# A change to a kernel

A Trainium2 kernel in raw Bass. Each change is traced through the code before it is run; then its result is given, and at the end why.

## The inputs

From the reference program:

~~~python
kernel_name = 'mk_conv_preact_d4_conv_nchw256_r4_1f32fe'
~~~

The reference program's inputs, by name, type and shape:

~~~text
x: float32 [16, 64, 16, 16]
L0_conv_pre_w: float32 [64, 64]
L0_conv_pre_b: float32 [64]
L0_conv_pre_gn_g: float32 [64]
L0_conv_pre_gn_b: float32 [64]
L0_conv_sp_w1: float32 [64, 16]
L0_conv_sp_b1: float32 [16]
L0_conv_sp_w2: float32 [16, 16]
L0_conv_sp_b2: float32 [16]
L0_conv_alpha_w: float32 [16, 24]
L0_conv_alpha_b: float32 [24]
L0_conv_mu_w: float32 [16, 24]
L0_conv_mu_b: float32 [24]
L0_conv_sigma_w: float32 [16, 24]
L0_conv_sigma_b: float32 [24]
L0_conv_mix_w: float32 [16, 24]
L0_conv_mix_b: float32 [24]
L0_conv_gate_w: float32 [16, 4]
L0_conv_gate_b: float32 [4]
L0_conv_post_w: float32 [64, 64]
L0_conv_post_b: float32 [64]
L0_conv_post_gn_g: float32 [64]
L0_conv_post_gn_b: float32 [64]
L1_conv_W_in: float32 [296, 64]
L1_conv_conv_w: float32 [160, 1, 3, 3]
L1_conv_conv_b: float32 [160]
L1_conv_dt_bias: float32 [8]
L1_conv_A_log: float32 [8]
L1_conv_D: float32 [8]
L1_conv_ln_g: float32 [128]
L1_conv_ln_b: float32 [128]
L1_conv_W_out: float32 [64, 128]
L2_conv_Wq: float32 [64, 64]
L2_conv_bq: float32 [64]
L2_conv_Wk: float32 [64, 64]
L2_conv_bk: float32 [64]
L2_conv_Wv: float32 [64, 64]
L2_conv_bv: float32 [64]
L2_conv_Wo: float32 [64, 64]
L2_conv_bo: float32 [64]
L3_conv_weight: float32 [64, 64, 3, 3]
L3_conv_bias: float32 [64]
L3_conv_off_w: float32 [18, 64, 3, 3]
L3_conv_off_b: float32 [18]
L3_conv_mask_w: float32 [9, 64, 3, 3]
L3_conv_mask_b: float32 [9]
~~~

## The kernel

This version passes the check below. Parts that the changes do not touch are left out, as marked.

~~~python
from contextlib import ExitStack
import numpy as np
import concourse.bass as bass
from concourse import mybir
F32 = mybir.dt.float32
BF16 = mybir.dt.bfloat16
ALU = mybir.AluOpType
ACT = mybir.ActivationFunctionType
AX = mybir.AxisListType
B, C, H, W = 16, 64, 16, 16
N = H * W
P = 128
NP = B // 2
# ... lines 14 to 17 left out
HP, WP = H + 2, W + 2
W3 = 3
NH2, HD2 = 8, 8
NQ = B // 4
WEIGHED = (2, 3, 4, 5, 6, 7)
ONES_PAIR = 1.0019378662109375
def ds(start, size):
    return bass.ds(start, size)
def from_turn(n, first):
    return not isinstance(n, int) or n >= first
# ... lines 28 to 36 left out
    def sb(self, name, shape, dt=F32):
        return self.ctx.enter_context(self.nc.sbuf_tensor(f"{self.name}_{name}", shape, dt))
# ... lines 39 to 42 left out
    def sems(self, names):
        return [self.sem(n) for n in names.split()]
class Steps:
    def __init__(self, eng, sem, n=0):
        self.eng, self.sem, self.n = eng, sem, n
    def __call__(self, ins):
        ins.then_inc(self.sem, 1)
        self.n += 1
        self.eng.wait_ge(self.sem, self.n)
    def free(self, ins):
        ins.then_inc(self.sem, 1)
        self.n += 1
    def settle(self):
        self.eng.wait_ge(self.sem, self.n)
class NormSignals:
    def __init__(self, mem):
        self.own, self.stats_ready, self.mean_ready, self.sp_ready, self.spread_ready, self.var_ready, self.sd_ready = (
            mem.sems("norm_own norm_stats norm_mean norm_sp norm_spread norm_var norm_sd"))
        self.norms = self.own_steps = 0
        self.x_bn, self.x_stats = mem.sb("x_bn", [P, NP, 6]), mem.sem("x_stats")
class GroupNorm:
    def __init__(self, mem, signals, name, avg, mean, spread, of_x=0):
        self.signals = signals
# ... lines 66 to 70 left out
        self.d, self.sp, self.var, self.sd, self.scale, self.shift = (
            mem.sb(f"{name}_{n}", [P, NP]) for n in ("d", "sp", "var", "sd", "scale", "shift"))
    def vector(self, dve, source=None, bias=None, gamma=None, beta=None):
        on, turn = self.signals, self.turn
        step = Steps(dve, on.own, on.own_steps)
# ... lines 76 to 104 left out
        on.own_steps = step.n
    def tensor(self, pe):
        on, turn = self.signals, self.turn
# ... lines 108 to 111 left out
    def scalar(self, act):
        on, turn = self.signals, self.turn
        act.wait_ge(on.var_ready, turn)
        act.activation(self.sd[:], self.sp[:], ACT.Sqrt).then_inc(on.sd_ready, 1)
class Weights:
    def __init__(self, m, ins):
        shapes = [
            dict(w_pre=[P, P], avg8=[P, P], l0_vec=[P, 6], w_s1=[P, 32], b_s1=[32, 1], w_s2=[32, P], b_s2=[P, 1],
                 same_group=[P, P], w_par=[P, NPAR], b_par=[P, NPAR], w_post=[P, P]),
# ... lines 121 to 127 stand in the diff
        cw = self.tile["conv_w"] = m.sb("conv_w", [P, 6, DI + 32])
        self.loads[1] += [(cw[C * e:C * e + C, 3 * k:3 * k + 3, :], ins["conv_w"][min(2 * k + e, 2):min(2 * k + e, 2) + 1].broadcast_to([C, 3, DI + 32]))
                          for k, e in ((0, 0), (0, 1), (1, 0), (1, 1))]
# ... lines 131 to 136 left out
    def named(self, names):
        return [self.tile[n] for n in names.split()]
def layer0(nc, ins, signals, weights, x, avg2, stacks):
    with Memory(nc, "L0") as m:
        w_pre, w_post, avg8, same_group, w_s1, w_s2, w_par, b_par, b_s1, b_s2, vec = weights.named(
            "w_pre w_post avg8 same_group w_s1 w_s2 w_par b_par b_s1 b_s2 l0_vec")
        xn, z = m.sb("xn", [P, NP, N]), m.sb("z", [P, NP, N])
# ... lines 144 to 151 left out
        gn_1 = GroupNorm(m, signals, "gn_1", avg8, y2[:, 0, 0:NP], y2[:, 2, 0:NP])
        gn_2 = GroupNorm(m, signals, "gn_2", avg8, y1[:, 0, 0:NP], y1[:, 2, 0:NP])
# ... lines 154 to 162 stand in the diff
        with nc.Block() as block:
            @block.gpsimd
# ... lines 165 to 186 left out
            def _(dve):
# ... lines 188 to 192 left out
                for p in range(NP):
                    dve.tensor_scalar(xn[:, p, :], x[:, p, :], gn_x.scale[:, p:p + 1], gn_x.shift[:, p:p + 1],
                                      ALU.mult, ALU.add).then_inc(xn_ready, 1)
                def y1_pair(p):
                    if p % 2 == 0:
                        dve.wait_ge(y1_ready, p // 2 + 1)
                    return y1[:, p, :]
# ... lines 200 to 206 stand in the diff
                dve.wait_ge(par_ready, 1)
                step(dve.tensor_tensor(par[:], par_ps, b_par[:, :].unsqueeze(1).broadcast_to([P, NP, NPAR]), ALU.add))
# ... lines 209 to 229 left out
                step(dve.tensor_tensor(c0[:], alpha[:], mix[:], ALU.mult))
                step(dve.tensor_tensor(c1[:], alpha[:], c0[:], ALU.subtract))
# ... lines 232 to 237 stand in the diff
                        dve.wait_ge(t_ready, k + 1)
                        for j in range(NB):
                            dve.tensor_scalar(poly[:, q, j, :], z[:, ds(k, 1), :], zc1[:, ds(k, 1), j], zc0[:, ds(k, 1), j],
                                              ALU.mult, ALU.add).then_inc(poly_ready, 1)
# ... lines 242 to 321 left out
def send_stack(eng, e, xpad_ready, stack_in, xpad, stack):
    for g in range(NQ):
        eng.wait_ge(xpad_ready, 2 * g + 2)
        src = xpad[:, 2 * g:2 * g + 2, :]
        dst = stack[:, 4 * g:4 * g + 4, :].rearrange("p (n e) s -> p n e s", e=2)
        eng.dma_start(dst[0:C, :, e, :], src[C * e:C * e + C]).then_inc(stack_in[g], 16)
        eng.dma_start(dst[C:P, :, e, 0:(HP - 1) * WP], src[C * e:C * e + C, :, WP:HP * WP]).then_inc(stack_in[g], 16)
def image(stack, b, n=1):
    return stack[:, ds(b, n), :].rearrange("p n (r c) -> p n r c", c=WP)
def tap(stack, b, g, n=1):
# ... lines 332 to 341 left out
def layer1(nc, ins, signals, weights, x, avg2):
    with Memory(nc, "L1") as m:
        w_in, cw, w_z, w_dt, w_out, w_out2, ident, center, ones, quarter, vec = weights.named(
# ... lines 345 to 347 left out
        xpad, stack = m.sb("xpad", [P, NP, HP * WP]), m.sb("stack", [P, B, HP * WP])
        xs, zs, bc = m.sb("xs", [P, 4, N]), m.sb("zs", [P, 4, N]), m.sb("bc", [P, NQ, N])
# ... lines 350 to 367 stand in the diff
                sp.wait_ge(edge_ready, 2)
                send_stack(sp, 0, xpad_ready, stack_in, xpad, stack)
# ... lines 370 to 375 left out
            def _(dve):
                gn.vector(dve)
                dve.wait_ge(edge_ready, 3)
                for p in range(NP):
                    dst = xpad[:, p, :].rearrange("p (r c) -> p r c", c=WP)[:, 1:1 + H, 1:1 + W]
                    dve.tensor_scalar(dst, x[:, p, :].rearrange("p (r c) -> p r c", c=W), gn.scale[:, p:p + 1], gn.shift[:, p:p + 1],
                                      ALU.mult, ALU.add).then_inc(xpad_ready, 1)
                weights.wait(dve, 1)
                dve.tensor_tensor(w_tap[:], cw[:], w_in[:, :].unsqueeze(1).broadcast_to([P, 6, DI + 32]), ALU.mult).then_inc(tap_ready, 1)
                dve.tensor_scalar(w_g[:], w_out[:], vec[:, 3:4], None, ALU.mult).then_inc(g_ready, 1)
# ... lines 386 to 392 stand in the diff
                dve.sem_inc(dt_v, 1)
                dve.wait_ge(dt_ln, 1)
                step(dve.scalar_tensor_tensor(out=da[:], in0=dt[:], scalar=0.0, in1=da[:], op0=ALU.max, op1=ALU.add))
                step(dve.tensor_scalar(da[:], da[:], a_exp[:], None, ALU.mult))
                dve.sem_inc(dt_v, 1)
                dve.wait_ge(da_tps, 1)
                step(dve.tensor_copy(da_t[:].rearrange("p q h j k -> p (q h j) k"), t_ps[:].rearrange("p a j (e k) -> p (a j e) k", k=32)[:, :, 0:NH1]))
# ... lines 400 to 413 stand in the diff
                    dve.wait_ge(added, q + 1)
                    for h in range(2):
                        dve.bn_stats(signals.x_bn[:, ds(2 * q + h, 1), :].rearrange("p i s -> p (i s)"),
                                     x[:, ds(2 * q + h, 1), :].rearrange("p i s -> p (i s)")).then_inc(signals.x_stats, 1)
# ... lines 418 to 455 left out
            def _(act):
# ... lines 457 to 461 left out
                act.wait_ge(dt_v, 1)
                act.activation(dt_e[:], dt_e[:], ACT.Exp).then_inc(dt_exp, 1)
                act.wait_ge(dt_exp, 1)
                act.wait_ge(act_own, 1)
                act.activation(da[:], dt_e[:], ACT.Ln, bias=1.0).then_inc(dt_ln, 1)
# ... lines 467 to 474 stand in the diff
                    act.activation(xs[:], xs_ps[:], ACT.Silu, bias=vec[:, 0:1]).then_inc(acts_ready, 1)
                    act.wait_ge(conv_ready, 2 * q + 2)
# ... lines 477 to 585 left out
def layer2(nc, ins, signals, weights, x, avg2, stacks):
    SLOTS = 8
# ... lines 588 to 596 left out
    with Memory(nc, "L2") as m:
        w_q, w_k, w_v, ident, w_o, b_v, vec = weights.named("w_q w_k w_v ident w_o b_v l2_vec")
        xn = m.sb("xn", [P, NP, N])
        parts = m.sb("parts", [P, 4, 2, 3, 2 * N], BF16)
# ... lines 601 to 603 left out
        full, rest = (e[:, 4 * k:4 * k + 4].rearrange("p (g s) n -> p g s n", s=2) for k in range(2))
        mx, m_neg, m_parts = m.sb("mx", [P, 2, 2, 8]), m.sb("m_neg", [8, 2, N]), m.sb("m_parts", [8, 2, 2, N], BF16)
        ctx, ctx_r, ctx_n, ctx_c = m.sb("ctx", [P, 2, 2, N]), m.sb("ctx_r", [P, 16]), m.sb("ctx_n", [P, 2, 2, 4 * HD2]), m.sb("ctx_c", [P, P])
        ring, ctx_ps, a_ps = m.ps("ring", [P, 6, 2 * N]), m.ps("ctx_ps", [P, 2 * N]), m.ps("a_ps", [P, 2 * N])
# ... lines 608 to 615 stand in the diff
         ctx_copied, o_ready, o_added, v_x_ready, norm_own, passed) = m.sems(
            "max_ps max_read mx_turned m_read m_hi m_ready m_stacked s_ready e_ready ev_done ctx_ready ctx_turned ctx_normed ctx_back "
            "ctx_copied o_ready o_added v_x_ready norm_own passed")
        def store_parts(eng, g):
            for s in range(2):
                eng.wait_ge(parts_ready, 2 * g + s + 1)
                for b in range(2):
                    dst = scratch[s][g].rearrange("t e d p b n -> b (e d p) t n")[b]
                    eng.dma_start(dst, parts[C * b:C * b + C, g, s]).then_inc(stored[2 * g + s], 16)
        def load_stacks(eng, g, s, slots=(0, 6)):
            eng.wait_ge(stacks.filled, 2 * g + 2)
            eng.wait_ge(stored[2 * g + s], 32)
            for slot, part in list(enumerate(((0, 0, 0, 1, 1, 2), (0, 1, 2, 0, 1, 0))[s]))[slots[0]:slots[1]]:
                src = scratch[s][g, part].rearrange("e d p b n -> (e d) (p b n)")
                dst = (q_st, k_st)[s][slot:P:SLOTS, g]
                eng.dma_start(dst.rearrange("r p b n s -> r (p b n s)"), src).then_inc(stacked[g], 16)
        with nc.Block() as block:
            @block.sync
            def _(sp):
                sp.sem_inc(m_stacked, 128)
                def send_maxima(i, j):
# ... lines 637 to 639 left out
                    for h in range(2):
                        for t in range(2):
                            row = C * h + SLOTS * t + TOP
                            dst = q_st[row:row + 1, ds(i, 1), :, b, j // 2, :].rearrange("t i p s -> t (i p) s")
# ... lines 644 to 682 left out
            def _(dve):
                gn.vector(dve)
# ... lines 685 to 691 stand in the diff
                        if g > 1:
# ... lines 693 to 698 stand in the diff
                                      ring[:, 2 * h:2 * h + 2].rearrange("p a (t c) -> p (a t) c", c=P),
                                      b_v[:, :].unsqueeze(1).broadcast_to([P, 8, P]), ALU.add).then_inc(v_all_ready, 1)
# ... lines 701 to 707 left out
                def normalize(n):
                    dve.wait_ge(ctx_turned, n + 1)
                    if n:
                        dve.wait_ge(ctx_back, n)
                    cols = a_ps[:, :].rearrange("p (g q j k) -> p (g q) j k", g=2, q=2, j=4)
                    dve.reciprocal(ctx_r[:].rearrange("p (a j) -> p a j", j=4), cols[:, :, :, HD2]).then_inc(norm_own, 1)
                    dve.wait_ge(norm_own, n + 1)
                    for q in range(2):
                        dve.tensor_tensor(ctx_n[:, q].rearrange("p g (j d) -> p g j d", d=HD2), cols[:, q::2, :, 0:HD2],
                                                 ctx_r[:].rearrange("p (g q j) -> p g q j", g=2, q=2)[:, :, q, :].unsqueeze(3).broadcast_to([P, 2, 4, HD2]),
                                                 ALU.mult).then_inc(ctx_normed, 1)
                def add(n):
# ... lines 720 to 879 left out
def layer3(nc, ins, signals, weights, x, avg2):
    KK = 9
    TN = KK * N
    TW = KK * C // 3
# ... lines 884 to 1014 stand in the diff
                    u, q = KK * n + t, (n + t) % 2
                    more = n < NP - 1
# ... lines 1017 to 1023 left out
                def add(n):
# ... lines 1025 to 1027 left out
                for n in range(NP):
                    more = n < NP - 1
# ... lines 1030 to 1035 left out
                            add(n - 1)
                add(NP - 1)
            @block.scalar
# ... lines 1039 to 1065 stand in the diff
                    act.activation(parts[:, 1, cut], rest[:, j % 2], ACT.Copy).then_inc(mid_ready, 1)
                def take_cols(v, c):
                    act.wait_ge(col_ready, c + 1)
                    if v > 2:
                        act.wait_ge(s_ready, v)
                    act.activation(cols[:, v % 3], col_ps[:, c % 2], ACT.Copy).then_inc(col_read, 1)
                def take_t(b, c, k):
                    act.wait_ge(col_ready, c + 1)
                    act.activation(t_sb[:, b, k // 3, ds(KK * C + k % 3 * TW, TW)], col_ps[:, c % 2, 0:TW], ACT.Copy).then_inc(col_read, 1)
                def norm(n):
                    act.wait_ge(col_ready, 15 * n - 23)
# ... lines 1077 to 1086 stand in the diff
                    more = n < NP - 1
                    for t in range(KK):
                        c = 8 + 15 * n + col_step(t, more)
# ... lines 1090 to 1096 left out
                        if n < NP - 2 and h < len(hat_steps):
                            hat_step, j = hat_steps[h]
                            hat_step(n // 2 + 1, j)
                        if t == KK - 1 and n < NP - 2:
                            norm(n + 2)
            @block.tensor
# ... lines 1103 to 1109 stand in the diff
                            mm = pe.matmul(off_ps(g)[32 * j:32 * j + 32], w_off[:, k, :], tap(stack, 4 * g + j, k), start=(k == 0), stop=False)
# ... lines 1111 to 1116 stand in the diff
                        pe.wait_ge(first_read, w)
                    if from_turn(c, 2):
                        pe.wait_ge(col_read, c - 1)
                    for e, out in ((0, acc[:, b, N:N + TW]), (1, col_ps[:, c % 2, 0:TW])):
                        rows = slice(C * e, C * e + C)
                        mm = pe.matmul(out, xn[rows, b, k // 3 * P:(k // 3 + 1) * P], w_all[rows, k % 3 * TW:(k % 3 + 1) * TW],
                                       start=True, stop=True)
                        mm.then_inc((first_ready, col_ready)[e], 1)
                def spread_rows(v):
                    n, t = divmod(v, KK)
                    pe.wait_ge(s_ready, v + 1)
                    for h in range(2):
                        mm = pe.matmul(row_ps[:, v % 2, h], sel[0:3 * H, h], hats[0:3 * H, n % 2, :, t * N:(t + 1) * N], start=True, stop=True)
                    mm.then_inc(row_ready, 1)
# ... lines 1131 to 1137 stand in the diff
                def samples(n, b, t):
                    u, q = KK * n + t, (b + t) % 2
                    pe.wait_ge(s_ready, u + 3)
                    if t == 0:
                        pe.wait_ge(added, n + 1)
                        pe.wait_ge(col_read, 15 * n + 7 if n else 6)
                        pe.wait_ge(first_read, 6 * n + 6)
                    for h in range(2):
                        for e in range(2):
                            mm = pe.matmul(acc[C * e:C * e + C, b, 0:N], t_sb[:, b, h, (KK * e + t) * C:(KK * e + t + 1) * C],
# ... lines 1148 to 1161 stand in the diff
                        v, c = KK * n + t, 8 + 15 * n + col_step(t, more)
                        if v + 1 < KK * NP:
# ... lines 1164 to 1175 left out
def program(nc, ins, out, layers=4):
    Memory.semaphores = ExitStack()
    with Memory.semaphores, Memory(nc, "all") as m:
        x, avg2 = m.sb("x", [P, NP, N]), m.sb("avg2", [P, P])
        x_out = m.sem("x_out")
        signals = NormSignals(m)
        weights = Weights(m, ins)
# ... lines 1183 to 1201 left out
def lay_out(a):
# ... lines 1203 to 1242 left out
    w_off = np.zeros((2, C, 2, W3, 32), f)
# ... lines 1244 to 1246 left out
    t["w_all"] = np.tile(a["L3_conv_weight"].transpose(1, 2, 3, 0).reshape(C, -1), (2, 1))
    bias = np.concatenate([a["L3_conv_off_b"][0::2], a["L3_conv_off_b"][1::2], a["L3_conv_mask_b"]])
    t["l3_vec"] = np.stack([np.tile(np.pad(bias, (0, 32 - 27)), 4), -(part % C // 4).astype(f), np.tile(a["L3_conv_bias"], 2)], 1)
    k, r = np.divmod(part, 3)
    col = part[None, :]
# ... lines 1252 to 1257 stand in the diff
    w_grid = np.zeros((P, 32), f)
    w_grid[0, :9], w_grid[1, 9:18], w_grid[2, :18] = 1, 1, np.concatenate([tap_y, tap_x]) - 1
# ... lines 1260 to 1262 left out
def kernel(**inputs):
# ... lines 1264 to 1267 left out
    for name, a in lay_out({k: np.asarray(v) for k, v in inputs.items()}).items():
        a = np.ascontiguousarray(a)
        arrays[f"in_{name}"] = a
        ins[name] = nc.dram_tensor(f"in_{name}", a.shape, mybir.dt.from_np(a.dtype), kind="ExternalInput").ap()
# ... lines 1272 to 1275 left out
~~~

## The check

Each version is built for the chip and then run in the instruction-level simulator with its race detector on. The run must end, and the outputs must be finite and agree with the reference within bounds. A version can fail by a data race, a semaphore race, a deadlock, NaN or inf, wrong values, a read of memory that it has not written, or a refusal by the build. The simulator fills memory that was never written with NaN and refuses most reads of bytes that still belong to an earlier tile.

## Change 1, to the kernel above

~~~diff
--- before.py
+++ after.py
@@ -121,7 +121,7 @@
             dict(w_in=[P, DI + 32], w_z=[P, DI], w_dt=[P, 32], w_out=[P, C], w_out2=[P, P], ident=[P, P], center=[P, P],
                  ones=[P, C], quarter=[P, 4], l1_vec=[P, 7]),
             dict(w_q=[P, P], w_k=[P, P], w_v=[P, P], w_o=[P, 2, C], b_v=[P, P], l2_vec=[P, 3]),
-            dict(w_off=[P, 6, 32], w_all=[P, W3 * W3 * C], sel=[P, 3, P], grid=[P, N], w_grid=[P, 32], l3_vec=[P, 3])]
+            dict(w_off=[P, 6, 32], w_all=[P, W3 * W3 * C], sel=[P, 3, P], grid=[P, N], w_grid=[P, 32], to_places=[P, 6, P + C], l3_vec=[P, 3])]
         self.loaded = m.sems("loaded0 loaded1 loaded2 loaded3")
         self.tile = {name: m.sb(name, shape) for layer in shapes for name, shape in layer.items()}
         self.loads = [[(self.tile[name][:], ins[name]) for name in layer] for layer in shapes]
@@ -154,9 +154,9 @@
         s1, s2 = y2[0:32, 4, 0:NP], y2[:, 6, 0:NP]
         par_ps = y2[:, 4, 0:NP * NPAR].rearrange("p (n k) -> p n k", n=NP)
         avg_in, *x_in = m.sems("avg_in x_in0 x_in1")
-        (own, xn_ready, y1_ready, norm1_ready, z_ready, s1_ready, h1_ready, s2_ready, h2_ready, h2_w_ready,
+        (xn_ready, y1_ready, norm1_ready, z_ready, s1_ready, h1_ready, s2_ready, h2_ready, h2_w_ready,
          par_ready, exp_in, exp_out, coef_ready) = m.sems(
-            "own xn_ready y1_ready norm1_ready z_ready s1_ready h1_ready s2_ready h2_ready h2_w_ready "
+            "xn_ready y1_ready norm1_ready z_ready s1_ready h1_ready s2_ready h2_ready h2_w_ready "
             "par_ready exp_in exp_out coef_ready")
         (uu_ready, e_ready, poly_ready, t_ready, t_used, norm2_ready, out_ready, added, odd_added) = m.sems(
             "uu_ready e_ready poly_ready t_ready t_used norm2_ready out_ready added odd_added")
@@ -200,7 +200,7 @@
                 weights.wait(dve, 0)
                 gn_1.vector(dve, y1_pair, vec[:, 0:1], vec[:, 1:2], vec[:, 2:3])
                 dve.sem_inc(norm1_ready, 1)
-                step = Steps(dve, own)
+                step = Steps(dve, signals.own, signals.own_steps)
                 dve.wait_ge(h2_ready, 1)
                 dve.tensor_tensor(h2_w[:], w_par[:, :].unsqueeze(1).broadcast_to([P, NP, NPAR]),
                                   h2[:, :].unsqueeze(2).broadcast_to([P, NP, NPAR]), ALU.mult).then_inc(h2_w_ready, 1)
@@ -232,6 +232,7 @@
                 step(dve.tensor_tensor(zc1[:], c1[:], inv[:], ALU.mult))
                 step(dve.tensor_tensor(zc0[:], c1[:], minus_mu[:], ALU.mult))
                 step(dve.tensor_tensor(zc0[:], zc0[:], c0[:], ALU.add))
+                signals.own_steps = step.n
                 with dve.Fori(0, NP // 2) as i:
                     for q in range(2):
                         k = 2 * i + q
@@ -350,18 +351,18 @@
         b_t, bt_all, da_t, v = m.sb("b_t", [P, 2, 4, 32]), m.sb("bt_all", [P, NQ, 2, 4, DS1]), m.sb("da_t", [P, NQ, 2, 4, NH1]), m.sb("v", [P, 2, 4, DI])
         kv, y, sq = m.sb("kv", [P, 4, DI]), m.sb("y", [P, 4, N]), m.sb("sq", [P, 4, N])
         dt, dt_e, da = zs, y, sq
-        o, var, sd = m.sb("o", [P, 2, N]), m.sb("var", [P, 2, N]), m.sb("sd", [P, 2, N])
+        o, var, lnvar, sd = (m.sb(n, [P, 2, N]) for n in ("o", "var", "lnvar", "sd"))
         xs_ps, z_ps, bc_ps = m.ps("xs_ps", [P, 4, N]), m.ps("z_ps", [P, 4, N]), m.ps("bc_ps", [P, NP])
         t_ps, k_ps = m.ps("t_ps", [P, 2, 4, DI]), m.ps("k_ps", [P, 2, N])
         gn = GroupNorm(m, signals, "gn", avg2, k_ps[:, 0, 0:NP], bc_ps[:], of_x=2)
         t_y = t_ps[:, :, :, :].rearrange("p h j d -> p (h j d)").rearrange("p (j n) -> p j n", n=N)
-        (own, edge_ready, xpad_ready, tap_ready, g_ready, cen_ps, cen_ready, dt_ps, dt_v, dt_exp, dt_ln, act_own, da_tps, bc_conv, bc_ready) = m.sems(
-            "own edge_ready xpad_ready tap_ready g_ready cen_ps cen_ready dt_ps dt_v dt_exp dt_ln act_own da_tps bc_conv bc_ready")
+        (edge_ready, xpad_ready, tap_ready, g_ready, cen_ps, cen_ready, dt_ps, dt_v, dt_exp, dt_ln, act_own, da_tps, bc_conv, bc_ready) = m.sems(
+            "edge_ready xpad_ready tap_ready g_ready cen_ps cen_ready dt_ps dt_v dt_exp dt_ln act_own da_tps bc_conv bc_ready")
         stack_in = m.sems("stack_in0 stack_in1 stack_in2 stack_in3")
         (conv_ready, acts_ready, bt_ready, xt_ready, bt_copied, v_ready, kv_ps, kv_ready, y_ps, y_own, y_ready, cen_y, sq_ready, o_ready,
          var_ready, o_copied) = m.sems(
             "conv_ready acts_ready bt_ready xt_ready bt_copied v_ready kv_ps kv_ready y_ps y_own y_ready cen_y sq_ready o_ready var_ready o_copied")
-        added, scaled, sd_ready = m.sems("added scaled sd_ready")
+        added, scaled, sd_ready, ln_ready = m.sems("added scaled sd_ready ln_ready")
         with nc.Block() as block:
             @block.sync
             def _(sp):
@@ -386,7 +387,7 @@
                 dve.wait_ge(cen_ps, 2)
                 dve.tensor_copy(w_cen[:], k_ps[:, 0, 0:C]).then_inc(cen_ready, 1)
                 dve.tensor_copy(b_out[:], k_ps[:, 0, C:C + 1]).then_inc(cen_ready, 1)
-                step = Steps(dve, own)
+                step = Steps(dve, signals.own, signals.own_steps)
                 dve.wait_ge(dt_ps, 16)
                 step(dve.tensor_scalar(dt[:], t_y, vec[:, 5:6], None, ALU.add))
                 step(dve.scalar_tensor_tensor(out=dt_e[:], in0=dt[:], scalar=-1.0, in1=dt[:], op0=ALU.mult, op1=ALU.min))
@@ -400,14 +401,13 @@
                 dve.wait_ge(bt_ready, 1)
                 step(dve.tensor_copy(bt_all[:].rearrange("p q h j k -> p (q h j) k"),
                                      z_ps[:].rearrange("p q (h j k) -> p (q h j) k", h=2, k=32)[:, :, 0:DS1]))
+                signals.own_steps = step.n
                 dve.sem_inc(y_ready, 2)
                 dve.sem_inc(o_copied, 2)
                 def over_deviation(q):
                     dve.wait_ge(sd_ready, q + 1)
-                    dve.reciprocal(sd[:], sd[:]).then_inc(scaled, 1)
-                    dve.wait_ge(scaled, 2 * q + 1)
                     dve.tensor_tensor(sd[:], o[:], sd[:], ALU.mult).then_inc(scaled, 1)
-                    dve.wait_ge(scaled, 2 * q + 2)
+                    dve.wait_ge(scaled, q + 1)
                 def add(q):
                     x_quad = x[:, ds(2 * q, 2), :]
                     dve.scalar_tensor_tensor(out=x_quad, in0=sd[:], scalar=b_out[:], in1=x_quad, op0=ALU.add, op1=ALU.add).then_inc(added, 1)
@@ -467,8 +467,11 @@
                 act.wait_ge(bc_conv, 1)
                 act.activation(bc[:], z_ps[:], ACT.Silu, bias=vec[:, 1:2]).then_inc(bc_ready, 1)
                 def deviation(q):
+                    act.preload_act_table_set("natural_log_exp_and_others")
                     act.wait_ge(o_copied, 2 * q + 4)
-                    act.activation(sd[:], var[:], ACT.Sqrt).then_inc(sd_ready, 1)
+                    act.activation(lnvar[:], var[:], ACT.Ln).then_inc(ln_ready, 1)
+                    act.wait_ge(ln_ready, q + 1)
+                    act.activation(sd[:], lnvar[:], ACT.Exp, scale=-0.5).then_inc(sd_ready, 1)
                 def quad(q, first):
                     act.wait_ge(conv_ready, 2 * q + 1)
                     act.wait_ge(y_ready, 2 * q + 2)
@@ -608,8 +611,8 @@
         k_bank = lambda g: [ring[:, 4], ring[:, 5], ctx_ps[:], a_ps[:]][g]
         gn = GroupNorm(m, signals, "gn", avg2, a_ps[:, 0:NP], ctx_ps[:, 0:NP], of_x=3)
         scratch = [nc.dram_tensor(f"L2_{n}_parts", (NQ, 3, 2, HD2, 4, 2, 2 * N), BF16, kind="Internal").ap() for n in "qk"]
-        (own, xn_ready, q_ps_ready, k_ps_ready, full_ready, hi_ready, mid_ready, parts_ready, v_ps_ready, v_all_ready,
-         pool_own) = m.sems("own xn_ready q_ps_ready k_ps_ready full_ready hi_ready mid_ready parts_ready v_ps_ready v_all_ready pool_own")
+        (xn_ready, q_ps_ready, k_ps_ready, full_ready, hi_ready, mid_ready, parts_ready, v_ps_ready, v_all_ready,
+         pool_own) = m.sems("xn_ready q_ps_ready k_ps_ready full_ready hi_ready mid_ready parts_ready v_ps_ready v_all_ready pool_own")
         stored = m.sems(" ".join(f"stored_{s}{g}" for g in range(NQ) for s in "qk"))
         stacked = m.sems("stacked0 stacked1 stacked2 stacked3")
         (max_ps, max_read, mx_turned, m_read, m_hi, m_ready, m_stacked, s_ready, e_ready, ev_done, ctx_ready, ctx_turned, ctx_normed, ctx_back,
@@ -685,7 +688,7 @@
                 for p in range(NP):
                     dve.tensor_scalar(xn[:, p, :], x[:, p, :], gn.scale[:, p:p + 1], gn.shift[:, p:p + 1],
                                       ALU.mult, ALU.add).then_inc(xn_ready, 1)
-                step = Steps(dve, own)
+                step = Steps(dve, signals.own, signals.own_steps)
                 for g in range(NQ):
                     for s in range(2):
                         dve.wait_ge(hi_ready, 2 * g + s + 1)
@@ -693,6 +696,7 @@
                             dve.wait_ge(parts_ready, 2 * g + s - 3)
                         step(dve.tensor_tensor(rest[:, g % 2, s], full[:, g % 2, s], parts[:, g, s, 0], ALU.subtract))
                         dve.tensor_copy(parts[:, g, s, 1], rest[:, g % 2, s]).then_inc(mid_ready, 1)
+                signals.own_steps = step.n
                 for h in range(2):
                     dve.wait_ge(v_ps_ready, h + 1)
                     dve.tensor_tensor(v_all[:, 4 * h:4 * h + 4].rearrange("p n t e c -> p (n t) (e c)"),
@@ -884,131 +888,168 @@
     CH = 4
     THIRD = TN // 3
     with Memory(nc, "L3") as m:
-        w_off, w_all, sel_f, grid, w_grid, vec = weights.named("w_off w_all sel grid w_grid l3_vec")
+        w_off, w_all, sel_f, grid, w_grid, to_places, vec = weights.named("w_off w_all sel grid w_grid to_places l3_vec")
         sel = m.sb("sel", [P, 3, P], BF16)
         xpad, stack = m.sb("xpad", [P, NP, HP * WP]), m.sb("stack", [P, B, HP * WP])
         off, sig = m.sb("off", [P, NQ, N]), m.sb("sig", [P, NQ, N])
-        hat, mask = m.sb("hat", [P, TN]), m.sb("mask", [C, TN])
+        hat, mask = m.sb("hat", [P, 2, TN]), m.sb("mask", [C, 2, TN])
         rest, parts = m.sb("rest", [P, 2, THIRD]), m.sb("parts", [P, 3, TN], BF16)
         hats = m.sb("hats", [P, 2, 2, TN], BF16)
         xn, t_sb = m.sb("xn", [P, 2, N]), m.sb("t_sb", [P, 2, 2, 2 * KK * C])
         cols, s = m.sb("cols", [P, 3, 2 * N]), m.sb("s", [P, 2, 2, 2 * N])
         row_ps, col_ps, acc = m.ps("row_ps", [P, 2, 2, 2 * N]), m.ps("col_ps", [P, 2, 2 * N]), m.ps("acc", [P, 2, 2 * N])
-        off_ps = lambda g: row_ps[:, g // 2, g % 2, 0:N]
+        off_ps = lambda g: row_ps[:, (0, 0, 1, 1)[g], (0, 0, 0, 1)[g], 0:N]
+        pos_ps = row_ps[:, 1].rearrange("p h n -> p (h n)")[:, 0:THIRD]
+        mask_ps = (row_ps[0:C, 0, 1, 0:2 * N], acc[0:C, 1, 0:N])
         gn = GroupNorm(m, signals, "gn", avg2, acc[:, 0, 0:NP], acc[:, 1, 0:NP], of_x=4)
         off_dram = nc.dram_tensor("L3_offsets", (B, 3 * KK, N), F32, kind="Internal").ap()
         (edge_ready, xpad_ready, sel_ready, off_conv, off_ready, off_stored, dist_ready, hat_ready, masked, hi_ready,
-         rest_ready, mid_ready, parts_ready, mask_stored) = m.sems(
+         rest_ready, mid_ready, parts_ready, later_stored) = m.sems(
             "edge_ready xpad_ready sel_ready off_conv off_ready off_stored dist_ready hat_ready masked hi_ready "
-            "rest_ready mid_ready parts_ready mask_stored")
+            "rest_ready mid_ready parts_ready later_stored")
         stack_in = m.sems("stack_in0 stack_in1 stack_in2 stack_in3")
         hat_in, mask_in = m.sems("hat_in0 hat_in1 hat_in2"), m.sems("mask_in0 mask_in1 mask_in2")
         hats_in = m.sems("hats_in0 hats_in1")
-        (xn_ready, row_ready, col_ready, col_read, s_ready, s_used, added, first_ready, first_read) = m.sems(
-            "xn_ready row_ready col_ready col_read s_ready s_used added first_ready first_read")
-        def hat_split(eng):
+        (xn_ready, row_ready, col_ready, col_read, s_ready, s_used, added, first_ready, first_read, pos_spread, mask_spread) = m.sems(
+            "xn_ready row_ready col_ready col_read s_ready s_used added first_ready first_read pos_spread mask_spread")
+        by_place = off_dram.rearrange("(g j) r n -> j r g n", j=4)
+        def store_offsets(eng, quads, stored):
+            for j in range(4):
+                eng.dma_start(by_place[j, 0:2 * KK, quads], off[32 * j:32 * j + 2 * KK, quads]).then_inc(stored, 16)
+        def store_masks(eng, quads, stored):
+            for j in range(4):
+                eng.dma_start(by_place[j, 2 * KK:, quads], sig[32 * j + 2 * KK:32 * j + 3 * KK, quads]).then_inc(stored, 16)
+        def load_positions(eng, c, j):
+            taps = slice(KK * j // 3, KK * (j + 1) // 3)
+            for k in range(2):
+                src = off_dram[ds(CH * c, CH), KK * k:KK * k + KK][:, taps].rearrange("u r n -> u (r n)").unsqueeze(0).broadcast_to([H, CH, THIRD])
+                eng.dma_start(hat[C * k:C * k + C, c % 2, THIRD * j:THIRD * j + THIRD], src).then_inc(hat_in[j], 16)
+        def load_masks(eng, c, j):
+            taps = slice(KK * j // 3, KK * (j + 1) // 3)
+            src = off_dram[ds(CH * c, CH), 2 * KK:][:, taps].rearrange("u r n -> u (r n)").unsqueeze(0).broadcast_to([H, CH, THIRD])
+            eng.dma_start(mask[:, c % 2, THIRD * j:THIRD * j + THIRD], src).then_inc(mask_in[j], 16)
+        def send_half(eng, g, e):
+            src = xpad[:, 2 * g:2 * g + 2, :]
+            dst = stack[:, 4 * g:4 * g + 4, :].rearrange("p (n e) s -> p n e s", e=2)
+            eng.dma_start(dst[0:C, :, e, :], src[C * e:C * e + C]).then_inc(stack_in[g], 16)
+            eng.dma_start(dst[C:P, :, e, 0:(HP - 1) * WP], src[C * e:C * e + C, :, WP:HP * WP]).then_inc(stack_in[g], 16)
+        def send_group(eng, g):
+            eng.wait_ge(xpad_ready, 2 * g + 2)
+            for e in range(2):
+                send_half(eng, g, e)
+        def hat_split(eng, first=False):
             def weigh_hat(c, j):
                 cut = slice(THIRD * j, THIRD * j + THIRD)
                 eng.wait_ge(hat_ready, 3 * c + j + 1)
-                eng.wait_ge(mask_in[j], 16 * c + 16)
-                eng.tensor_tensor(hat[0:C, cut], hat[0:C, cut], mask[:, cut], ALU.mult).then_inc(masked, 1)
+                if c == 0 and j < 2:
+                    eng.wait_ge(mask_spread, j + 1)
+                    low, high = slice(THIRD * j, THIRD * j + 2 * N), slice(THIRD * j + 2 * N, THIRD * j + THIRD)
+                    eng.tensor_tensor(hat[0:C, 0, low], hat[0:C, 0, low], mask_ps[0], ALU.mult)
+                    eng.tensor_tensor(hat[0:C, 0, high], hat[0:C, 0, high], mask_ps[1], ALU.mult).then_inc(masked, 1)
+                else:
+                    eng.wait_ge(mask_in[j], 16 * c + (16 if j == 2 else 0))
+                    eng.tensor_tensor(hat[0:C, c % 2, cut], hat[0:C, c % 2, cut], mask[:, c % 2, cut], ALU.mult).then_inc(masked, 1)
             def take_rest(c, j):
                 cut = slice(THIRD * j, THIRD * j + THIRD)
                 if from_turn(3 * c + j, 2):
                     eng.wait_ge(parts_ready, 3 * c + j - 1)
                 eng.wait_ge(hi_ready, 3 * c + j + 1)
-                eng.tensor_tensor(rest[:, j % 2], hat[:, cut], parts[:, 0, cut], ALU.subtract).then_inc(rest_ready, 1)
+                eng.tensor_tensor(rest[:, j % 2], hat[:, c % 2, cut], parts[:, 0, cut], ALU.subtract).then_inc(rest_ready, 1)
             def take_last(c, j):
                 cut = slice(THIRD * j, THIRD * j + THIRD)
                 eng.wait_ge(mid_ready, 3 * c + j + 1)
                 eng.tensor_tensor(parts[:, 2, cut], rest[:, j % 2], parts[:, 1, cut], ALU.subtract).then_inc(parts_ready, 1)
+            if first:
+                return ((weigh_hat, 0), (take_rest, 0), (weigh_hat, 1), (take_last, 0), (take_rest, 1), (take_last, 1),
+                        (weigh_hat, 2), (take_rest, 2), (take_last, 2))
             return ((weigh_hat, 0), (weigh_hat, 1), (take_rest, 0), (weigh_hat, 2), (take_rest, 1), (take_last, 0),
                     (take_rest, 2), (take_last, 1), (take_last, 2))
         with nc.Block() as block:
             @block.sync
             def _(sp):
                 sp.wait_ge(edge_ready, 2)
-                send_stack(sp, 0, xpad_ready, stack_in, xpad, stack)
-                by_place = off_dram.rearrange("(g j) r n -> j r g n", j=4)
-                def store_offsets(quads):
-                    for j in range(4):
-                        sp.dma_start(by_place[j, 0:2 * KK, quads], off[32 * j:32 * j + 2 * KK, quads]).then_inc(off_stored, 16)
-                def store_masks(quads):
-                    for j in range(4):
-                        sp.dma_start(by_place[j, 2 * KK:, quads], sig[32 * j + 2 * KK:32 * j + 3 * KK, quads]).then_inc(mask_stored, 16)
-                def load_positions(c, j):
-                    taps = slice(KK * j // 3, KK * (j + 1) // 3)
-                    for k in range(2):
-                        src = off_dram[ds(CH * c, CH), KK * k:KK * k + KK][:, taps].rearrange("u r n -> u (r n)").unsqueeze(0).broadcast_to([H, CH, THIRD])
-                        sp.dma_start(hat[C * k:C * k + C, THIRD * j:THIRD * j + THIRD], src).then_inc(hat_in[j], 16)
-                def load_masks(c, j):
-                    taps = slice(KK * j // 3, KK * (j + 1) // 3)
-                    src = off_dram[ds(CH * c, CH), 2 * KK:][:, taps].rearrange("u r n -> u (r n)").unsqueeze(0).broadcast_to([H, CH, THIRD])
-                    sp.dma_start(mask[:, THIRD * j:THIRD * j + THIRD], src).then_inc(mask_in[j], 16)
-                def send_hats(b):
+                sp.wait_ge(xpad_ready, 2)
+                send_half(sp, 0, 0)
+                send_group(sp, 2)
+                def send_hats(b, taps=slice(0, TN)):
                     for k in range(2):
                         for e in range(2):
                             first = C * k + 2 * b + e
-                            sp.dma_start(hats[C * k:C * k + 3 * H, b, e, :], parts[first:C * k + C:CH]).then_inc(hats_in[b], 16)
-                def next_chunk(i, more):
-                    sp.wait_ge(parts_ready, 3 * i + 6)
+                            sp.dma_start(hats[C * k:C * k + 3 * H, b, e, taps], parts[first:C * k + C:CH, :, taps]).then_inc(hats_in[b], 16)
+                def next_chunk(c):
+                    sp.wait_ge(parts_ready, 3 * c + 3)
                     for b in range(2):
-                        sp.wait_ge(s_used, KK * (2 * i + b) + 10)
+                        sp.wait_ge(s_used, KK * (2 * (c - 1) + b) + 10)
                         send_hats(b)
-                        if more and b == 0:
+                        if c < B // CH - 1 and b == 0:
                             for j in range(3):
-                                load_positions(i + 2, j)
-                                load_masks(i + 2, j)
+                                load_positions(sp, c + 1, j)
+                                load_masks(sp, c + 1, j)
                 sp.wait_ge(off_ready, 1)
-                store_offsets(slice(0, 1))
+                store_offsets(sp, slice(0, 1), off_stored)
                 sp.wait_ge(off_ready, 2)
-                store_masks(slice(0, 1))
-                sp.wait_ge(off_stored, 64)
-                load_positions(0, 0)
-                sp.wait_ge(mask_stored, 64)
-                load_masks(0, 0)
-                for j in range(1, 3):
-                    load_positions(0, j)
-                    load_masks(0, j)
-                sp.wait_ge(off_ready, 2 * NQ)
-                store_offsets(slice(1, NQ))
-                store_masks(slice(1, NQ))
+                store_masks(sp, slice(0, 1), off_stored)
+                sp.wait_ge(off_stored, 128)
+                load_positions(sp, 0, 2)
+                load_masks(sp, 0, 2)
+                sp.wait_ge(parts_ready, 2)
+                send_hats(0, slice(0, 2 * THIRD))
+                sp.wait_ge(later_stored, 128)
+                sp.wait_ge(hat_in[2], 32)
+                sp.wait_ge(mask_in[2], 16)
+                for j in range(3):
+                    load_positions(sp, 1, j)
+                    load_masks(sp, 1, j)
                 sp.wait_ge(parts_ready, 3)
-                send_hats(0)
+                sp.wait_ge(hats_in[0], 64)
+                send_hats(0, slice(2 * THIRD, TN))
                 send_hats(1)
-                sp.wait_ge(off_stored, 128)
-                sp.wait_ge(mask_stored, 128)
-                for j in range(3):
-                    load_positions(1, j)
-                    load_masks(1, j)
-                with sp.Fori(0, B // CH - 2) as i:
-                    next_chunk(i, True)
-                next_chunk(B // CH - 2, False)
+                sp.wait_ge(later_stored, 256)
+                for c in range(1, B // CH):
+                    next_chunk(c)
             @block.gpsimd
             def _(pool):
                 pad_stack(pool, edge_ready, xpad, stack)
-                with pool.Fori(1, B // CH) as c:
+                pool.wait_ge(edge_ready, 2)
+                send_group(pool, 1)
+                send_group(pool, 3)
+                pool.wait_ge(off_ready, 3)
+                store_offsets(pool, slice(1, 2), later_stored)
+                pool.wait_ge(off_ready, 4)
+                store_masks(pool, slice(1, 2), later_stored)
+                pool.wait_ge(off_ready, 2 * NQ)
+                pool.wait_ge(later_stored, 128)
+                store_offsets(pool, slice(2, NQ), later_stored)
+                store_masks(pool, slice(2, NQ), later_stored)
+                for c in range(1, B // CH):
                     for hat_step, j in hat_split(pool):
                         hat_step(c, j)
             @block.vector
             def _(dve):
                 gn.vector(dve)
+                def normalize(n):
+                    dve.tensor_scalar(xn[:, n, :], x[:, n, :], gn.scale[:, n:n + 1], gn.shift[:, n:n + 1], ALU.mult, ALU.add).then_inc(xn_ready, 1)
                 dve.wait_ge(edge_ready, 2)
                 for p in range(NP):
                     dst = xpad[:, p, :].rearrange("p (r c) -> p r c", c=WP)[:, 1:1 + H, 1:1 + W]
                     dve.tensor_scalar(dst, x[:, p, :].rearrange("p (r c) -> p r c", c=W), gn.scale[:, p:p + 1], gn.shift[:, p:p + 1],
                                       ALU.mult, ALU.add).then_inc(xpad_ready, 1)
+                    if p == 1:
+                        normalize(0)
+                normalize(1)
                 weights.wait(dve, 3)
                 dve.tensor_copy(sel[:], sel_f[:]).then_inc(sel_ready, 1)
-                for n in range(2):
-                    dve.tensor_scalar(xn[:, n, :], x[:, n, :], gn.scale[:, n:n + 1], gn.shift[:, n:n + 1], ALU.mult, ALU.add).then_inc(xn_ready, 1)
                 def take_first_image(b, w, k):
                     dve.wait_ge(first_ready, w + 1)
                     dve.tensor_copy(t_sb[:, b, k // 3, ds(k % 3 * TW, TW)], acc[:, b, N:N + TW]).then_inc(first_read, 1)
-                for hat_step, j in hat_split(dve):
+                for k in range(4):
+                    take_first_image(0, k, k)
+                for step, (hat_step, j) in enumerate(hat_split(dve, first=True)):
                     hat_step(0, j)
-                for k in range(6):
-                    take_first_image(0, k, k)
+                    if step == 1:
+                        take_first_image(0, 4, 4)
+                    if step == 6:
+                        take_first_image(0, 5, 5)
                 dve.sem_inc(s_ready, 2)
                 dve.sem_inc(added, 2)
                 def sample(n, t):
@@ -1039,27 +1080,34 @@
             def _(act):
                 gn.scalar(act)
                 act.wait_ge(edge_ready, 2)
-                send_stack(act, 1, xpad_ready, stack_in, xpad, stack)
+                act.wait_ge(xpad_ready, 2)
+                send_half(act, 0, 1)
+                act.preload_act_table_set("sigmoid_and_others")
                 weights.wait(act, 3)
-                for g in range(NQ):
+                def take_offsets(g):
                     act.wait_ge(off_conv, g + 1)
                     act.activation(off[:, g], off_ps(g), ACT.Identity, bias=vec[:, 0:1]).then_inc(off_ready, 1)
                     act.activation(sig[:, g], off_ps(g), ACT.Sigmoid, bias=vec[:, 0:1]).then_inc(off_ready, 1)
                 def take_distance(c, j):
                     cut = slice(THIRD * j, THIRD * j + THIRD)
-                    act.wait_ge(hat_in[j], 32 * c + 32)
-                    act.activation(hat[:, cut], hat[:, cut], ACT.Abs, bias=vec[:, 1:2]).then_inc(dist_ready, 1)
+                    if c == 0 and j < 2:
+                        act.wait_ge(pos_spread, j + 1)
+                        positions = pos_ps
+                    else:
+                        act.wait_ge(hat_in[j], 32 * c + (32 if j == 2 else 0))
+                        positions = hat[:, c % 2, cut]
+                    act.activation(hat[:, c % 2, cut], positions, ACT.Abs, bias=vec[:, 1:2]).then_inc(dist_ready, 1)
                 def make_hat(c, j):
                     cut = slice(THIRD * j, THIRD * j + THIRD)
                     act.wait_ge(dist_ready, 3 * c + j + 1)
-                    act.activation(hat[:, cut], hat[:, cut], ACT.Relu, bias=1.0, scale=-1.0).then_inc(hat_ready, 1)
+                    act.activation(hat[:, c % 2, cut], hat[:, c % 2, cut], ACT.Relu, bias=1.0, scale=-1.0).then_inc(hat_ready, 1)
                 def take_first(c, j):
                     cut = slice(THIRD * j, THIRD * j + THIRD)
                     act.wait_ge(masked, 3 * c + j + 1)
-                    if from_turn(c, 1):
-                        for b in range(2):
-                            act.wait_ge(hats_in[b], 64 * c)
-                    act.activation(parts[:, 0, cut], hat[:, cut], ACT.Copy).then_inc(hi_ready, 1)
+                    if c:
+                        act.wait_ge(hats_in[0], 64 * c + 64)
+                        act.wait_ge(hats_in[1], 64 * c)
+                    act.activation(parts[:, 0, cut], hat[:, c % 2, cut], ACT.Copy).then_inc(hi_ready, 1)
                 def take_second(c, j):
                     cut = slice(THIRD * j, THIRD * j + THIRD)
                     act.wait_ge(rest_ready, 3 * c + j + 1)
@@ -1077,10 +1125,22 @@
                     act.activation(xn[:, n % 2, :], x[:, n, :], ACT.Identity, scale=gn.scale[:, n:n + 1], bias=gn.shift[:, n:n + 1]).then_inc(xn_ready, 1)
                 hat_steps = ((take_distance, 0), (make_hat, 0), (take_distance, 1), (make_hat, 1), (take_first, 0), (take_distance, 2),
                              (make_hat, 2), (take_first, 1), (take_second, 0), (take_first, 2), (take_second, 1), (take_second, 2))
-                for hat_step, j in hat_steps:
+                for k in range(4):
+                    take_t(0, k, k)
+                take_offsets(0)
+                for hat_step, j in ((take_distance, 0), (make_hat, 0), (take_distance, 1), (take_first, 0), (make_hat, 1)):
                     hat_step(0, j)
-                for k in range(6):
-                    take_t(0, k, k)
+                take_t(0, 4, 4)
+                for hat_step, j in ((take_second, 0), (take_first, 1)):
+                    hat_step(0, j)
+                take_offsets(1)
+                for hat_step, j in ((take_second, 1), (take_distance, 2), (make_hat, 2)):
+                    hat_step(0, j)
+                take_offsets(2)
+                take_first(0, 2)
+                take_t(0, 5, 5)
+                take_second(0, 2)
+                take_offsets(3)
                 for t in range(2):
                     take_cols(t, 6 + t)
                 for n in range(NP):
@@ -1103,7 +1163,7 @@
             def _(pe):
                 gn.tensor(pe)
                 weights.wait(pe, 3)
-                for g in range(NQ):
+                def conv_offsets(g):
                     pe.wait_ge(stack_in[g], 64)
                     for k in range(6):
                         for j in range(4):
@@ -1111,6 +1171,14 @@
                     for j in range(4):
                         mm = pe.matmul(off_ps(g)[32 * j:32 * j + 32], w_grid[:], grid[:], start=False, stop=True)
                     mm.then_inc(off_conv, 1)
+                def spread_positions(j):
+                    for t in range(3):
+                        mm = pe.matmul(pos_ps[:, t * N:(t + 1) * N], to_places[:, 3 * j + t, 0:P], off[:, 0], start=True, stop=True)
+                    mm.then_inc(pos_spread, 1)
+                def spread_masks(j):
+                    for t in range(3):
+                        mm = pe.matmul(mask_ps[t // 2][:, t % 2 * N:t % 2 * N + N], to_places[:, 3 * j + t, P:], sig[:, 0], start=True, stop=True)
+                    mm.then_inc(mask_spread, 1)
                 pe.sem_inc(s_used, 2)
                 def weigh(b, w, c, k):
                     if from_turn(w, 1):
@@ -1131,7 +1199,9 @@
                 def spread_cols(v, c):
                     n, t = divmod(v, KK)
                     if t == 0 and n:
-                        pe.wait_ge(hats_in[n % 2], 64 * (n // 2 + 1))
+                        pe.wait_ge(hats_in[n % 2], 64 * (n // 2 + (1 if n % 2 else 2)))
+                    if v == 6:
+                        pe.wait_ge(hats_in[0], 128)
                     pe.wait_ge(col_read, c - 1)
                     pe.matmul(col_ps[:, c % 2], sel[C:C + 3 * H, 2], hats[C:C + 3 * H, n % 2, :, t * N:(t + 1) * N],
                               start=True, stop=True).then_inc(col_ready, 1)
@@ -1148,14 +1218,31 @@
                                            s[:, q, h, e * N:(e + 1) * N], start=(t == 0 and h == 0), stop=(t == KK - 1 and h == 1))
                     mm.then_inc(s_used, 1)
                 pe.wait_ge(xn_ready, 1)
-                for k in range(6):
+                for k in range(4):
                     weigh(0, k, k, k)
-                pe.wait_ge(off_ready, 2 * NQ)
+                conv_offsets(0)
+                weigh(0, 4, 4, 4)
+                pe.wait_ge(off_ready, 1)
+                spread_positions(0)
+                pe.wait_ge(off_ready, 2)
+                spread_masks(0)
+                pe.wait_ge(dist_ready, 1)
+                spread_positions(1)
+                pe.wait_ge(masked, 1)
+                spread_masks(1)
+                conv_offsets(1)
+                pe.wait_ge(dist_ready, 2)
+                conv_offsets(2)
+                weigh(0, 5, 5, 5)
+                conv_offsets(3)
+                pe.wait_ge(off_ready, 4)
+                pe.wait_ge(masked, 2)
                 pe.wait_ge(sel_ready, 1)
                 pe.wait_ge(hats_in[0], 64)
                 spread_cols(0, 6)
                 spread_rows(0)
                 spread_cols(1, 7)
+                pe.wait_ge(off_ready, 2 * NQ)
                 for n in range(NP):
                     more = n < NP - 1
                     for t in range(KK):
@@ -1252,6 +1339,12 @@
     rows = [(part[:, None] < 48) & (k[:, None] == 8 * h + col // W) for h in range(2)]
     k = (part - 64) // 3
     t["sel"] = np.stack(rows + [(part[:, None] >= 64) & (part[:, None] < 112) & (k[:, None] == col % W)], 1).astype(f)
+    to_places = np.zeros((P, 6, P + C), f)
+    for tap_at in range(6):
+        for u in range(4):
+            for kind, first in enumerate((0, C, P)):
+                to_places[32 * u + 9 * kind + tap_at, tap_at, first + u:first + C:4] = 1
+    t["to_places"] = to_places
     tap_y, tap_x = np.divmod(np.arange(9), 3)
     pos_y, pos_x = np.divmod(np.arange(N), W)
     t["grid"] = np.concatenate([np.stack([pos_y, pos_x, np.ones(N)]), np.zeros((P - 3, N))]).astype(f)
~~~

### Trace

1. The hunks in order.
 - Weights: `to_places` [P,6,192], 4608 B per partition, kept for all layers.
 - layer0, layer1, layer2: local `own` goes; `Steps(dve, signals.own, signals.own_steps)`, with the count stored back.
 - layer1: `lnvar`, `ln_ready`; Sqrt plus reciprocal becomes Ln then Exp(-0.5); one `scaled` per turn.
 - layer3: `hat`, `mask` doubled by chunk parity; `off_ps` remapped; `pos_ps`, `mask_ps` new; chunk 0, thirds 0 and 1, spread through PE rather than DRAM; stores and stack sends split over sp, act, pool; `hats` of image pair 0 sent in two pieces; PE, ACT and DVE reordered.
 - lay_out: `to_places` constants.

2. Semaphore count: three `own` go, `ln_ready`, `pos_spread` and `mask_spread` come, and `mask_stored` is renamed `later_stored`. The net is zero.

3. Shared `own`. `GroupNorm.vector` starts at `on.own_steps` and ends with `on.own_steps = step.n`. Each layer's `Steps` starts from that count and writes it back, so the next norm continues monotonically. Only DVE increments in the printed lines. Whether an unseen line uses `step` after the store cannot be seen.

4. layer1. `act.wait_ge(ln_ready, q + 1)` separates Ln from Exp on ACT. Exp(-0.5 ln v) equals 1/sqrt(v), so dropping the reciprocal keeps the value. At q=0 `scaled` reaches 1 and the wait is 1; at q=3 both are 4. `var` is read before `sd_ready`, which now rises later, so any wait on it is stricter. The Trainium skill lists `natural_log_exp_and_others` as holding both functions. The lines that form `var` are left out.

5. Space in layer3: xpad 10368, stack 20736, off and sig 8192, hat and mask 36864, rest 6144, parts 13824, hats 18432, xn 2048, t_sb 18432, cols 6144, s 8192, sel 768, which is 150144 B. x (8192) and roughly 20 KiB of weights leave it well under about 208 KiB. The layer2 total cannot be formed; it grows by 4608 B.

6. `to_places`. Row 32u+9·kind+tap sends to column first+u+4h. So output partition 4h+u receives image u's row, matching `broadcast_to([H, CH, THIRD])`. Kinds 0, 1, 2 are y, x and mask, the order of `bias`. Index 3j+t is the tap of third j. Columns `P:` give 64 mask rows. All 128 rows of `off[:, 0]` and `sig[:, 0]` are written, since each `off_ps` matmul fills 32 rows; no NaN enters the sum.

7. PSUM banks. row_ps is R0..R3; acc is A0, A1. off_ps: R0, R0, R2, R3. pos_ps covers R2 and half of R3; each 256-column matmul stays in one bank. mask_ps: R1 and A1 columns 0..255.
 - weigh(0..4): A0 and col_ps, guarded by `first_read` w and `col_read` c-1.
 - spread_positions(0): R2, R3, fresh. ACT reads after `pos_spread` 1.
 - spread_masks(0): R1, A1; DVE reads after `mask_spread` 1.
 - spread_positions(1) follows `dist_ready` 1, so ACT's read is finished.
 - spread_masks(1) follows `masked` 1.
 - conv_offsets(1) into R0: PE already passed `off_ready` 2, so both ACT reads of R0 are done.
 - conv_offsets(2), (3) into R2, R3 follow `dist_ready` 2.
 - spread_rows(0) into R0, R1 follows `off_ready` 4 and `masked` 2; rows into R2, R3 follow `off_ready` 8.
 Every overwrite has its wait. The spreads all use start=True, stop=True, so clearing `has_written` over a bank loses no open group.

8. Does `masked` cover the first of the two multiplies, which has no increment? Both are on DVE, which the Trainium skill describes as strict FIFO, the next op not starting until the pipe empties. The second does not read the first's output, so the read-after-write hazard does not arise, and the second's increment follows the first. Each has one PSUM input, and all operands start at partition 0.

9. Deadlock trace for chunk 0.
 - DVE copies images 0..3; ACT take_t 0..3; PE conv(0), weigh 4, positions, masks.
 - ACT distance 0, hat 0, distance 1 (`pos_spread` 2, which needs only `dist_ready` 1), then take_first 0 (`masked` 1).
 - DVE take_rest 0, image 4 (`first_ready` 5 already), weigh_hat 1 (`hat_ready` 2, `mask_spread` 2).
 - ACT take_t 4, take_second 0, take_first 1 (`masked` 2), offsets 1 (`off_conv` 2 from conv(1), fed by pool's group 1).
 - DVE last 0, rest 1; ACT second 1, distance 2 (`hat_in[2]` 32), hat 2; DVE weigh_hat 2 needs `mask_in[2]` 16, then image 5.
 - PE weigh 5 needs `first_read` 5 and `col_read` 4, both earlier. ACT offsets 2 needs `off_conv` 3, before weigh 5 on PE. DVE rest 2, ACT take_t 5, second 2, offsets 3 follow. No cycle.

10. sp. Stores reach `off_stored` 128 before loading third 2. After `parts_ready` 2 it sends 1536 columns: four DMAs, 64. `later_stored` 128 comes from pool after `off_ready` 4. Chunk 1 loads into parity 1, then `parts_ready` 3 and the remaining pieces. None of these wait on PE's main loop.

11. Semaphore sharing. The second piece on `hats_in[0]` follows `sp.wait_ge(hats_in[0], 64)`; pool issues quads 2..3 after `later_stored` 128; `hat_in[2]` and `mask_in[2]` are drained before chunk 1. So partial DMA counts cannot mix.

12. Counts. hat_in at c=1: 32, 32, 64, matching 32c plus 32 for j=2. mask_in: 16, 16, 32. PE at n=2 waits 64·3=192 = 128+64; n=6 waits 320 = 128+3·64; n=7 waits 256 = 64·4. take_first c=1 waits 128 and 64, so `parts` is not overwritten while being sent.

13. Is tap 6 read before its piece lands? `if v == 6: pe.wait_ge(hats_in[0], 128)` precedes cols(6). The opening order is cols 0, rows 0, cols 1, and rows run one tap ahead, so rows(6) follows; part of that loop is left out.

14. rest[:,0] is used by turn 2 on DVE and turn 3 on Pool. take_rest turn 3 waits only `parts_ready` 2, but its `hi_ready` 4 needs `hats_in[0]` 128, sent after `parts_ready` 3. Ordered.

15. Double buffering: chunk 2 into hat[:,0] is issued after `parts_ready` 6, chunk 3 into hat[:,1] after 9; prior readers are done. Chunk 2 DRAM rows follow `later_stored` 256. mask[:,0] thirds 0, 1 are unread in chunk 0. Pool takes only c≥1, so it never touches PSUM.

16. Stack sends: group 0 gets 32 from sp and 32 from act, the others 64 from one engine each, after `edge_ready` 2 and the `xpad_ready` waits. normalize(0) precedes PE's `xn_ready` 1.

17. No fault is found. The riskiest access is mask_ps in R1 and A1, reused by spread_rows and samples; `pe.wait_ge(masked, 2)` closes it. Left-out lines and the layer2 space are the remaining doubt. The forecast is a pass.

Verdict before the run: it passes the check (chance of passing: 79 in 100).

### Result

The version passed the check.

## Why change 1 passed

A near version failed with a semaphore race:

~~~text
SemaphoreRace: SP (I-4391) increments semaphore 239:L3_hat_in2 from 32 to 48 and is not ordered after Activation (I-5074)'s wait for it >= 32, which can be met by SP (I-4376) (incremented it to 16), SP (I-4377) (incremented it to 32) and also by SP (I-4377) (incremented it to 32) and this update: on hardware the wait may pass after either.
~~~

From that version to this one:

~~~diff
--- before.py
+++ after.py
@@ -938,5 +938,5 @@
             for e in range(2):
                 send_half(eng, g, e)
-        def hat_split(eng):
+        def hat_split(eng, first=False):
             def weigh_hat(c, j):
                 cut = slice(THIRD * j, THIRD * j + THIRD)
@@ -960,6 +960,9 @@
                 eng.wait_ge(mid_ready, 3 * c + j + 1)
                 eng.tensor_tensor(parts[:, 2, cut], rest[:, j % 2], parts[:, 1, cut], ALU.subtract).then_inc(parts_ready, 1)
-            return ((weigh_hat, 0), (take_rest, 0), (weigh_hat, 1), (take_last, 0), (take_rest, 1), (take_last, 1),
-                    (weigh_hat, 2), (take_rest, 2), (take_last, 2))
+            if first:
+                return ((weigh_hat, 0), (take_rest, 0), (weigh_hat, 1), (take_last, 0), (take_rest, 1), (take_last, 1),
+                        (weigh_hat, 2), (take_rest, 2), (take_last, 2))
+            return ((weigh_hat, 0), (weigh_hat, 1), (take_rest, 0), (weigh_hat, 2), (take_rest, 1), (take_last, 0),
+                    (take_rest, 2), (take_last, 1), (take_last, 2))
         with nc.Block() as block:
             @block.sync
@@ -993,4 +996,6 @@
                 send_hats(0, slice(0, 2 * THIRD))
                 sp.wait_ge(later_stored, 128)
+                sp.wait_ge(hat_in[2], 32)
+                sp.wait_ge(mask_in[2], 16)
                 for j in range(3):
                     load_positions(sp, 1, j)
@@ -1040,5 +1045,5 @@
                 for k in range(4):
                     take_first_image(0, k, k)
-                for step, (hat_step, j) in enumerate(hat_split(dve)):
+                for step, (hat_step, j) in enumerate(hat_split(dve, first=True)):
                     hat_step(0, j)
                     if step == 1:
~~~

The tightest place is `hat_in[2]`. SP issues `load_positions(sp, 0, 2)`, two DMAs of 16 each, and ACT waits for 32 in `take_distance(0, 2)`. SP then goes on to `load_positions(sp, 1, j)`, whose j=2 loads raise the same semaphore. The waits between, `parts_ready` 2 and `later_stored` 128, do not show that those first loads have landed. In the kernel before the change, `sp.wait_ge(parts_ready, 3)` stood ahead of the chunk 1 loads, and `parts_ready` 3 needs third 2 to have been consumed.

`sp.wait_ge(hat_in[2], 32)` closes this: the count is complete before any chunk 1 load is issued, so only the first two loads can meet ACT's wait. The near version lacks that line, and its message names SP (I-4391) raising `L3_hat_in2` from 32 to 48 unordered with Activation (I-5074)'s wait for 32, first met by SP (I-4376) and (I-4377). `sp.wait_ge(mask_in[2], 16)` does the same for the masks; a race there without it is likely.

The deciding rule is in the message. The Trainium skill's DMA page agrees: with two DMAs in flight on one semaphore, early engine completions of the later one can fill the earlier one's count.

On a chip. No chip run of this version is shown, and a pass in the simulator leaves that open.

The trace in hindsight. The forecast was right. Step 11 decided it: it says that `hat_in[2]` and `mask_in[2]` "are drained before chunk 1", the point at which the near version failed.

Step 8 is false in "the next op not starting until the pipe empties". The Trainium skill says an op that is not held starts earlier; the second multiply keeps the first's start quadrants and neither has a pointer scalar, so it is not held. The two multiplies work on disjoint columns of `hat` (`low` and `high`), and the increment that the second multiply carries covers the first too, which still closes that step for the checker.

Steps 3, 4, 5 and 13 rested partly on left-out lines. The pass settles the layer2 space, and for the simulator the unseen `step` uses and the order of `spread_rows(6)`.

To carry over. When DMA loads are moved ahead of the wait that showed earlier loads on the same semaphore had been consumed, check that the issuing engine still waits, before it issues the next loads, for the full earlier count or for something that follows the consumer's wait for that count.
